# A change to a kernel

A Trainium2 kernel in raw Bass. Each change is traced through the code before it is run; then its result is given, and at the end why.

## The inputs

From the reference program:

~~~python
kernel_name = 'mk_cond_seq_d4_seqx_r2_28f49e'
~~~

The reference program's inputs, by name, type and shape:

~~~text
x: float32 [8, 512, 512]
cond_2048: float32 [8, 1024]
cond_1024: float32 [8, 512]
mask_BxS_ik0: int32 [8, 512]
mask_BxSx1_fk1: float32 [8, 512, 1]
mask_BxS_ff1: float32 [8, 512]
L0_cond_norm_scale: float32 [512]
L0_cond_norm_bias: float32 [512]
L0_cond_Wq: float32 [512, 512]
L0_cond_bq: float32 [512]
L0_cond_Wk: float32 [512, 512]
L0_cond_bk: float32 [512]
L0_cond_Wv: float32 [512, 512]
L0_cond_bv: float32 [512]
L0_cond_film_emb_W: float32 [1024, 1024]
L0_cond_film_emb_b: float32 [1024]
L0_cond_film_norm_scale: float32 [512]
L0_cond_film_norm_bias: float32 [512]
L0_cond_film_out_W: float32 [512, 512]
L0_cond_film_out_b: float32 [512]
L1_cond_ln_w: float32 [512]
L1_cond_ln_b: float32 [512]
L1_cond_Wq: float32 [512, 512]
L1_cond_bq: float32 [512]
L1_cond_Wk: float32 [512, 512]
L1_cond_bk: float32 [512]
L1_cond_Wv: float32 [512, 512]
L1_cond_bv: float32 [512]
L1_cond_W_emb: float32 [1024, 1024]
L1_cond_b_emb: float32 [1024]
L1_cond_ln2_w: float32 [512]
L1_cond_ln2_b: float32 [512]
L1_cond_W_out: float32 [512, 512]
L1_cond_b_out: float32 [512]
L2_cond_norm_w: float32 [512]
L2_cond_norm_b: float32 [512]
L2_cond_q_w: float32 [512, 512]
L2_cond_q_b: float32 [512]
L2_cond_k_w: float32 [512, 512]
L2_cond_k_b: float32 [512]
L2_cond_v_w: float32 [512, 512]
L2_cond_v_b: float32 [512]
L2_cond_emb_w: float32 [1024, 1024]
L2_cond_emb_b: float32 [1024]
L2_cond_sb_norm_w: float32 [512]
L2_cond_sb_norm_b: float32 [512]
L2_cond_out_w: float32 [512, 512]
L2_cond_out_b: float32 [512]
L3_cond_norm1_g: float32 [512]
L3_cond_norm1_b: float32 [512]
L3_cond_norm2_g: float32 [512]
L3_cond_norm2_b: float32 [512]
L3_cond_Wx: float32 [1024, 512]
L3_cond_bx: float32 [1024]
L3_cond_Wz: float32 [1024, 512]
L3_cond_bz: float32 [1024]
L3_cond_Wf: float32 [512, 1024]
L3_cond_bf: float32 [512]
L3_cond_Wada: float32 [1536, 1024]
L3_cond_bada: float32 [1536]
L3_cond_Wc1: float32 [1024, 1024]
L3_cond_bc1: float32 [1024]
L3_cond_Wc2: float32 [1024, 1024]
L3_cond_bc2: float32 [1024]
L3_cond_Wdbc1: float32 [96, 1024]
L3_cond_Wdt1: float32 [1024, 64]
L3_cond_bdt1: float32 [1024]
L3_cond_Alog1: float32 [1024, 16]
L3_cond_Dp1: float32 [1024]
L3_cond_Wdbc2: float32 [96, 1024]
L3_cond_Wdt2: float32 [1024, 64]
L3_cond_bdt2: float32 [1024]
L3_cond_Alog2: float32 [1024, 16]
L3_cond_Dp2: float32 [1024]
~~~

## The kernel

This version passes the check below. Parts that the changes do not touch are left out, as marked.

~~~python
import concourse.bass as bass
from concourse import mybir
from contextlib import ExitStack
F32 = mybir.dt.float32
I32 = mybir.dt.int32
ALU = mybir.AluOpType
ACT = mybir.ActivationFunctionType
AX = mybir.AxisListType
P = 128
B = 8
T = 512
D = 512
E = 1024
N = 16
R = 64
TT = T // P
DT = D // P
ET = E // P
# ... lines 19 to 21 left out
NW, NB, BQ, BK, FS, FH, N2W, N2B = range(8)
G2, B2, BX, BC, BZ, BDT, DPC = 0, 4, 8, 16, 32, 40, 56
class Stages:
    def __init__(self, plan):
        self.plan, self.first, self.by, self.per = plan, {}, [], {}
# ... lines 27 to 32 left out
    def full(self, b, name, k=0):
        return (b + 1) * self.n + self.first[name] + k + 1
    def drained(self, b, name, k=0):
        at = self.first[name] + k
        engine = self.by[at]
        return engine, (b + 1) * self.per[engine] + self.by[: at + 1].count(engine)
    def before(self, b, name, k, ring):
        at = self.first[name] + k - ring
# ... lines 41 to 45 left out
def absent(stages, eng, semaphore, by, b, first, n=1):
    plan = stages.plan
    at = [i[0] for i in plan].index(first)
# ... lines 49 to 51 left out
    before = (b + 1) * count(plan) + count(plan[:at])
    if not isinstance(before, int) or before > 0:
        eng.wait_ge(semaphore, before)
    eng.sem_inc(semaphore, count(plan[at:at + n]))
# ... lines 56 to 65 left out
def prologue(nc, sems, d, mod_all, banks):
    with ExitStack() as ctx:
        sb = lambda n, s, t=F32: ctx.enter_context(nc.sbuf_tensor("pro_" + n, s, t))
        sem = lambda n: sems.take("pro_" + n)
        cond = sb("cond", [B, E])
        ident = sb("ident", [P, P])
        silu_t = sb("silu_t", [P, ET, B])
        w_mod = [sb(f"w_mod{i}", [P, ET, 512]) for i in range(2)]
        cols = sb("cols", [P, 3, 8 * DT])
        raw = sb("raw", [P, 2 * DT, B])
# ... lines 76 to 88 stand in the diff
            @block.sync
            def _(sp):
                sp.dma_start(cond[:, :], d["cond"]).then_inc(loaded, 16)
                sp.dma_start(ident[:, :], d["ident"]).then_inc(loaded, 16)
                sp.dma_start(cols[:, :, :], d["att_cols"]).then_inc(loaded, 16)
                sp.dma_start(ada_bias[:, :, :].rearrange("b r n -> b (r n)"),
                             d["ada_rows"].broadcast_to([B, 5 * D])).then_inc(loaded, 16)
                sp.dma_start(wz[:, :, :], d["wz"].rearrange("(k p) n -> p k n", p=P)).then_inc(loaded, 16)
                for i, (w, c0) in enumerate(pieces):
                    if i >= 2:
# ... lines 99 to 115 stand in the diff
                for i in range(2):
                    sp.wait_ge(stored[i], 128)
            @block.scalar
            def _(act):
                act.wait_ge(loaded, 80)
                act.activation(cond[:, :], cond[:, :], ACT.Silu).then_inc(silu_ready, 1)
            @block.tensor
            def _(pe):
                pe.wait_ge(silu_ready, 1)
                for k in range(ET):
                    last = pe.transpose(banks[0][:, k * B:(k + 1) * B], cond[:, k * P:(k + 1) * P], ident[0:B, 0:B])
                last.then_inc(silu_t_full, 1)
                pe.wait_ge(silu_t_ready, 1)
                for i in range(9):
# ... lines 130 to 146 stand in the diff
                        i = s * 8 + m
                        if i >= 2:
# ... lines 149 to 163 stand in the diff
                def step(ins):
                    ins.then_inc(mod_step, 1)
                    steps[0] += 1
                    dve.wait_ge(mod_step, steps[0])
                dve.wait_ge(silu_t_full, 1)
                dve.tensor_copy(silu_t[:, :, :].rearrange("p k b -> p (k b)"), banks[0][:, 0:ET * B]
# ... lines 170 to 193 stand in the diff
                step(dve.tensor_tensor(ada_bias[:, 1, :], ada_bias[:, 1, :], ada[:, 0, :], ALU.add))
                step(dve.tensor_tensor(ada[:, 0, :], ada[:, 1, :], ada_bias[:, 0, :], ALU.mult))
                step(dve.tensor_copy(ada[:, 1, :], ada_bias[:, 1, :]))
                dve.sem_inc(ada_ready, 1)
# ... lines 198 to 208 stand in the diff
    dh = D // H
    linear = layer < 2
    if linear:
# ... lines 212 to 217 left out
    def bank_of(name, k):
        if linear:
            return banks[(st.first[name] + k) % 8]
        return banks[(4 if name in ("V", "YT", "K", "Q") else 0) + k]
    pre = f"l{layer}_"
# ... lines 223 to 225 left out
    with ExitStack() as ctx:
        sb = lambda n, s, t=F32: ctx.enter_context(nc.sbuf_tensor(pre + n, s, t))
        sem = lambda n: sems.take(pre + n)
        w = [sb(f"w{i}", [P, DT, D]) for i in range(4)]
        cols = sb("cols", [P, 8 * DT])
        rows = sb("rows", [P, 3, D])
        ident = sb("ident", [P, P])
        block_mask = sb("block_mask", [P, P])
        minus_half = sb("minus_half", [P, TT])
        keep_in = sb("keep_in", [P, B * TT], I32 if layer == 0 else F32)
# ... lines 236 to 240 left out
        xn = sb("xn", [P, TT, D])
        xn_t = sb("xn_t", [P, DT, T])
        k_t = sb("k_t", [P, DT, T])
        v_tm = sb("v_tm", [P, TT, D])
# ... lines 245 to 255 left out
        if linear:
            k_tm, q_tm, y = (sb(n, [P, TT, D]) for n in ("k_tm", "q_tm", "y"))
            h_t = sb("h_t", [P, DT, T])
            attn = sb("attn", [P, DT, P])
        else:
            prob = sb("prob", [P, 2 * HG, T])
            prob_t = sb("prob_t", [P, 2, HG, TT, T])
            y_t = sb("y_t", [P, DT, T])
            y, h_t = prob[:, 0:TT, :], prob[:, TT:2 * TT, :]
            s_max = sb("s_max", [P, TT * H])
        w_loaded, const_ready, passed = sem("w_loaded"), sem("const_ready"), sem("passed")
        half_ready = sem("half_ready")
        x_loaded = [sem(f"x_loaded{j}") for j in range(2)]
        mask_loaded = [sem(f"mask_loaded{j}") for j in range(2)]
        x_stored = [sem(f"x_stored{j}") for j in range(2)]
        psum_full = sem("psum_full")
        drained = {"act": sem("act_drained"), "dve": sem("dve_drained")}
        mask_ready, stats_ready, mv_ready = sem("mask_ready"), sem("stats_ready"), sem("mv_ready")
# ... lines 274 to 290 left out
        def batches(eng, body):
            with eng.Fori(0, B // 2 - 1) as pair:
# ... lines 293 to 373 left out
        def attention_dve(dve, b):
            def scores(g):
                for i in range(HG):
# ... lines 377 to 380 left out
                    dve.sem_inc(passed, 1)
# ... lines 382 to 384 left out
            def y_copy(quad):
                dve.wait_ge(pv_done, b * NG + quad + 1)
                dve.tensor_copy(y_t[:, quad, :], banks[6 + quad % 2][:, :]).then_inc(y_drained, 1)
            scores(0)
            for g in range(TT * NG):
                if g + 1 < TT * NG:
                    scores(g + 1)
                for i in range(HG):
# ... lines 393 to 396 left out
                    dve.tensor_copy(prob_t[:, (g // TT) % 2, i, :, (g % TT) * P:(g % TT + 1) * P],
                                    banks[4 + u % 2][:, :].rearrange("p (m n) -> p m n", m=TT)).then_inc(pt_ready, 1)
# ... lines 399 to 404 left out
            for t in range(TT):
                dve.wait_ge(psum_full, st.full(b, "YT", t))
                dve.tensor_tensor(y[:, t, :].rearrange("p (h e) -> p h e", e=dh),
                                  bank_of("YT", t)[:, :].rearrange("p (h e) -> p h e", e=dh),
                                  q_sum[:, t, :].unsqueeze(2).broadcast_to([P, H, dh]), ALU.mult
                                  ).then_inc(drained["dve"], 1)
            dve.wait_ge(*wait_drained(b, "YT", TT - 1))
        with nc.Block() as block:
            @block.sync
            def _(sp):
                for j in range(2):
                    sp.sem_inc(x_stored[j], 16)
                for i in range(4):
                    sp.dma_start(w[i][:, :, :], d["att_w"][layer, i].rearrange("(k p) n -> p k n", p=P)
                                 ).then_inc(w_loaded, 16)
                sp.dma_start(cols[:, :], d["att_cols"][:, layer, :]).then_inc(w_loaded, 16)
                sp.dma_start(rows[:, :, :].rearrange("p r n -> p (r n)"),
                             d["att_rows"][layer:layer + 1, :].broadcast_to([P, 3 * D])).then_inc(w_loaded, 16)
                sp.dma_start(ident[:, :], d["ident"]).then_inc(w_loaded, 16)
                sp.dma_start(block_mask[:, :], d["block_masks"][:, 1 if dh == 64 else 0, :]).then_inc(w_loaded, 16)
                sp.dma_start(keep_in[:, :], d[f"mask{layer}_t"]).then_inc(w_loaded, 16)
                def load(b, j):
                    sp.dma_start(x[j][:, :, :], x_in[b].rearrange("(t p) n -> p t n", p=P)).then_inc(x_loaded[j], 16)
                    sp.dma_start(mask_in[j][:, :], d[f"mask{layer}"][b].broadcast_to([P, T])).then_inc(mask_loaded[j], 16)
                load(0, 0)
                load(1, 1)
                def body(b, pair, j, more):
                    if more:
                        sp.wait_ge(xb_ready, b + 1)
                        sp.sem_inc(passed, 1)
                        sp.wait_ge(mask_ready, b + 2)
                        sp.sem_inc(passed, 1)
                        load(b + 2, j)
                    sp.wait_ge(out_ready, (b + 1) * TT)
                    sp.sem_inc(passed, 1)
                    sp.dma_start(x_out[b].rearrange("(t p) n -> p t n", p=P), out[j][:, :, :]
                                 ).then_inc(x_stored[j], 16)
                with sp.Fori(0, B // 2 - 1) as pair:
                    for j in range(2):
                        body(pair * 2 + j, pair, j, True)
                for j in range(2):
                    body(B - 2 + j, B // 2 - 1, j, False)
                for j in range(2):
                    sp.wait_ge(x_stored[j], B // 2 * 16 + 16)
            @block.gpsimd
            def _(pool):
                pool.memset(minus_half[:, :], -0.5).then_inc(half_ready, 1)
                pool.wait_ge(half_ready, 1)
                pool.wait_ge(w_loaded, 9 * 16)
                def norms(b, pair, j):
                    pool.wait_ge(mv_ready, (b + 1) * TT)
                    pool.sem_inc(passed, 1)
                    pool.tensor_scalar(rstd[:, :], mv[:, :, 1], EPS, 0.0, ALU.add, ALU.add).then_inc(var_ready, 1)
                    pool.wait_ge(var_ready, b + 1)
                    pool.tensor_tensor(rstd[:, :], rstd[:, :], minus_half[:, :], ALU.pow).then_inc(rstd_ready, 1)
                    pool.wait_ge(x_stored[j], pair * 16 + 16)
                    pool.sem_inc(passed, 1)
                    pool.wait_ge(xn_ready, (b + 1) * TT)
                    pool.tensor_tensor(out[j][:, :, :], x[j][:, :, :],
                                       rows[:, 2, :].unsqueeze(1).broadcast_to([P, TT, D]), ALU.add
                                       ).then_inc(xb_ready, 1)
                def body(b, pair, j, last):
# ... lines 467 to 469 left out
                    pool.sem_inc(passed, 1)
                    pool.tensor_scalar(y_rstd[:, :], y_mv[:, :, 1], EPS, 0.0, ALU.add, ALU.add).then_inc(y_var_ready, 1)
                    pool.wait_ge(y_var_ready, b + 1)
                    pool.tensor_tensor(y_rstd[:, :], y_rstd[:, :], minus_half[:, :], ALU.pow).then_inc(y_rstd_ready, 1)
                norms(0, 0, 0)
                batches(pool, body)
            @block.scalar
            def _(act):
                act.wait_ge(w_loaded, 9 * 16)
                col = lambda v, k: cols[:, v * DT + k:v * DT + k + 1]
                def drain(b, name, k, out, func, **kw):
                    act.wait_ge(psum_full, st.full(b, name, k))
                    act.activation(out, bank_of(name, k)[:, :], func, **kw).then_inc(drained["act"], 1)
                def next_norms(b):
                    for k in range(DT):
                        drain(b, "T", k, xn_t[:, k, :], ACT.Identity, scale=col(NW, k), bias=col(NB, k))
                def next_k(b):
                    for k in range(DT):
                        drain(b, "K", k, k_t[:, k, :], ACT.Identity, bias=col(BK, k))
                def next_q(b):
                    for k in range(DT):
                        drain(b, "Q", k, q_t[:, k, :], ACT.Identity, bias=col(BQ, k))
                def next_exps(b):
                    act.wait_ge(k_max_ready, 2 * (b + 2))
                    for k in range(DT):
                        act.activation(k_t[:, k, :], k_t[:, k, :], ACT.Exp, bias=k_max[:, k:k + 1],
                                       accum_out=k_sum[:, k:k + 1]).then_inc(k_exp_ready, 1)
                    for t in range(TT):
                        act.wait_ge(q_sub_ready, (b + 1) * TT + t + 1)
                        act.activation(q_tm[:, t, :], q_tm[:, t, :], ACT.Exp).then_inc(q_exp_ready, 1)
                def body(b, pair, j, last):
# ... lines 501 to 513 left out
                    for k in range(DT):
                        drain(b, "TY", k, h_t[:, k, :], ACT.Silu,
                              scale=mod_all["gain"][:, layer, k, bass.ds(b, 1)],
                              bias=mod_all["shift"][:, layer, k, bass.ds(b, 1)])
# ... lines 518 to 530 left out
                    next_exps(-1)
                else:
                    next_q(-1)
                batches(act, body)
            @block.tensor
            def _(pe):
                pe.wait_ge(w_loaded, 9 * 16)
                wq, wk, wv, wo = w
                def next_k(b):
                    pe.wait_ge(xn_ready, (b + 2) * TT)
                    transposes(pe, b, "T", xn)
                    pe.wait_ge(*wait_drained(b, "T", DT - 1))
                    project_t(pe, b, "K", wk)
                def next_q(b):
                    if linear:
                        project(pe, b, "Q", xn_t, wq)
                    else:
                        project_t(pe, b, "Q", wq)
                def body(b, pair, j, last):
                    project(pe, b, "V", xn_t, wv)
                    if linear:
                        pe.wait_ge(k_norm_ready if layer == 0 else k_exp_ready, (b + 1) * DT)
# ... lines 553 to 557 left out
                        for g in range(DT):
                            wait_bank(pe, b, "A", g)
                            for t in range(TT):
                                k_part, v_part = (i[:, t, g * P:(g + 1) * P] for i in (k_tm, v_tm))
                                lhs_t, rhs = (v_part, k_part) if layer == 0 else (k_part, v_part)
# ... lines 563 to 586 left out
                    pe.wait_ge(*wait_drained(b, "TY", DT - 1))
                    project(pe, b, "O", h_t, wo)
                first = [i[0] for i in plan].index("T")
                absent(st, pe, psum_full, "pe", -1, plan[0][0], first)
                next_k(-1)
                absent(st, pe, psum_full, "pe", -1, "TY", 1)
                next_q(-1)
                absent(st, pe, psum_full, "pe", -1, "O", 1)
                batches(pe, body)
            @block.vector
            def _(dve):
                dve.sem_inc(mask_ready, 1)
                dve.wait_ge(w_loaded, 9 * 16)
                if layer == 0:
                    dve.tensor_scalar(keep[:, :], keep_in[:, :], 1.0, None, ALU.not_equal).then_inc(const_ready, 1)
                else:
                    dve.tensor_copy(keep[:, :], keep_in[:, :]).then_inc(const_ready, 1)
                dve.wait_ge(const_ready, 1)
                col = lambda v, k: cols[:, v * DT + k:v * DT + k + 1]
                def norm_stats(b, src, out, agg, stats_sem, agg_sem):
                    for t in range(TT):
                        dve.bn_stats(out[:, t, :], src[:, t, :]).then_inc(stats_sem, 1)
                    for t in range(TT):
                        dve.wait_ge(stats_sem, b * TT + t + 1)
                        dve.sem_inc(passed, 1)
                        dve.bn_aggr(agg[:, t, :], out[:, t, :]).then_inc(agg_sem, 1)
                def mask(b, pair, j):
                    dve.wait_ge(mask_loaded[j], pair * 16 + 16)
                    if layer == 0:
# ... lines 616 to 620 left out
                def norms(b, pair, j):
                    if linear:
                        mask(b, pair, j)
# ... lines 624 to 626 left out
                    if not isinstance(b, int) or b > 0:
                        dve.wait_ge(psum_full, st.full(b - 2, "T", DT - 1))
# ... lines 629 to 631 left out
                def next_k(b):
                    dve.wait_ge(mask_ready, b + 3)
                    for k in range(DT):
                        dve.wait_ge(psum_full, st.full(b, "K", k))
                        dve.scalar_tensor_tensor(k_t[:, k, :], bank_of("K", k)[:, :], col(BK, k), mask_add[:, :],
                                                 ALU.add, ALU.add).then_inc(drained["dve"], 1)
# ... lines 638 to 642 left out
                def next_q(b):
                    for t in range(TT):
                        dve.wait_ge(psum_full, st.full(b, "Q", t))
# ... lines 646 to 653 left out
                def body(b, pair, j, last):
# ... lines 655 to 673 left out
                    if linear:
# ... lines 675 to 681 left out
                        for g in range(DT):
                            dve.wait_ge(psum_full, st.full(b, "A", g))
                            if layer == 0:
                                ins = dve.tensor_tensor(attn[:, g, :], bank_of("A", g)[:, 0:P], block_mask[:, :],
                                                        ALU.mult)
                            else:
                                ins = dve.scalar_tensor_tensor(attn[:, g, :], bank_of("A", g)[:, 0:P],
# ... lines 689 to 713 left out
                    for t in range(TT):
                        dve.wait_ge(psum_full, st.full(b, "O", t))
# ... lines 716 to 727 left out
def ssm_layer(nc, sems, d, mod_all, banks, x_in, x_out):
# ... lines 729 to 739 left out
    GE = 4
# ... lines 741 to 744 left out
    SCANNED = 2 + GE
    BUILT = {"Z1": 0, "MX": 1, "Z0": 2}
    with ExitStack() as ctx:
        sb = lambda n, s, t=F32: ctx.enter_context(nc.sbuf_tensor("ssm_" + n, s, t))
        sem = lambda n: sems.take("ssm_" + n)
        ident = sb("ident", [P, P])
        w_ring = [sb(f"w_ring{i}", [P, DT, P]) for i in range(2)]
        w_out = sb("w_out", [P, ET, D])
        w_dbc = sb("w_dbc", [P, 2, ET, R + 2 * N])
        w_dt = sb("w_dt", [R, 2, E])
        neg_a = sb("neg_a", [P, 2, ET, N])
        bf_row = sb("bf_row", [P, D])
        ada = sb("ada", [P, 3, D])
        gate = sb("gate", [P, D])
# ... lines 759 to 761 left out
        state = [work[:, 2 + i] for i in range(2)]
        skip, xs, xn = work[:, 0], work[:, 1], work[:, 2]
        x = sb("x", [P, TT, D])
        xn_t = sb("xn_t", [P, DT, T])
        z = [sb(f"z{s}", [P, ET, T]) for s in range(2)]
        delta = sb("delta", [P, ET, T])
        soft = sb("soft", [P, 2, T])
        mx = sb("mx", [P, ET, T])
        y_sum = sb("y_sum", [P, ET, T])
        acc = sb("acc", [P, TT, GE * P])
        b_rows = sb("b_rows", [P, 2, CH, T])
        dbc_t = sb("dbc_t", [R + 2 * N, T])
        dbc_tm = sb("dbc_tm", [P, TT, R + 2 * N])
# ... lines 775 to 780 left out
        cols = mod_all["ssm_cols"]
        bzc = mod_all["bzc"]
        w_loaded, const_ready, passed = sem("w_loaded"), sem("const_ready"), sem("passed")
# ... lines 784 to 787 left out
        full = sem("full")
        drained = {"act": sem("act_drained"), "dve": sem("dve_drained")}
# ... lines 790 to 796 left out
        da_ready, dbu_ready, scanned, turned, added = sem("da_ready"), sem("dbu_ready"), sem("scanned"), sem("turned"), sem("added")
        silu_ready, gated, out_ready = sem("silu_ready"), sem("gated"), sem("out_ready")
# ... lines 799 to 816 left out
        with nc.Block() as block:
            @block.sync
            def _(sp):
                sp.dma_start(ident[:, :], d["ident"]).then_inc(w_loaded, 16)
                sp.dma_start(w_dbc[:, :, :, :], d["wdbcT"].rearrange("s (k p) n -> p s k n", p=P)).then_inc(w_loaded, 16)
                sp.dma_start(w_dt[:, :, :], d["wdtT"].rearrange("s r n -> r s n")).then_inc(w_loaded, 16)
                sp.dma_start(neg_a[:, :, :, :].rearrange("p s k n -> p (s k n)"), d["alog"]).then_inc(w_loaded, 16)
                sp.dma_start(bf_row[:, :], d["bf_row"].broadcast_to([P, D])).then_inc(w_loaded, 16)
                def load_x(b):
                    sp.dma_start(x[:, :, :], x_in[b].rearrange("(t p) n -> p t n", p=P)).then_inc(x_loaded, 16)
                    sp.dma_start(ada[:, :, :].rearrange("p r n -> p (r n)"),
                                 d["ada_d"][bass.ds(b, 1), :].broadcast_to([P, 3 * D])).then_inc(ada_loaded, 16)
                def store_resid(b):
                    sp.wait_ge(resid_ready, (b + 1) * 3)
                    sp.sem_inc(passed, 1)
                    sp.dma_start(d["resid_d"][b].rearrange("(t p) n -> p t n", p=P), x[:, :, :]
                                 ).then_inc(resid_stored, 16)
                def store_b(b, s, count):
                    sp.wait_ge(*wait_drained(b, f"DBC{s}", 0))
                    sp.sem_inc(passed, 1)
# ... lines 837 to 889 left out
            def _(pool):
# ... lines 891 to 900 left out
                def norms(b):
                    rsqrt(b, mv, rstd, mv_ready, var_ready, rstd_ready)
                    rsqrt(b, mv2, rstd2, mv2_ready, var2_ready, rstd2_ready)
                    rows = lambda row: row.unsqueeze(1).broadcast_to([P, TT, D])
# ... lines 905 to 928 left out
                def body(b, first, last):
                    pool.wait_ge(resid_ready, (b + 1) * 3)
                    pool.wait_ge(full, st.full(b - 1, "T", DT - 1))
                    direction(b, 0)
                    if not last:
# ... lines 934 to 936 left out
                        pool.wait_ge(full, st.full(b, "T", DT - 1))
# ... lines 938 to 942 left out
            def _(act):
                act.wait_ge(w_loaded, 5 * 16)
                flat = neg_a[:, :, :, :].rearrange("p s k n -> p (s k n)")
                act.activation(flat, flat, ACT.Exp).then_inc(const_ready, 1)
                act.wait_ge(const_ready, 1)
                act.activation(flat, flat, ACT.Copy, scale=-1.0).then_inc(const_ready, 1)
                act.wait_ge(const_ready, 2)
                def drain(b, name, k, out, func, bank=None, **kw):
                    act.wait_ge(full, st.full(b, name, k))
# ... lines 952 to 958 left out
                def drain_tile(b, name, m, j, following):
# ... lines 960 to 966 left out
                    else:
                        drain(b, name, m, out, ACT.Identity, bank=j, bias=bias)
# ... lines 969 to 972 left out
                def norms(b):
                    for k in range(DT):
                        drain(b, "T", k, xn_t[:, k, :], ACT.Identity, scale=cols[:, G2 + k:G2 + k + 1],
                              bias=cols[:, B2 + k:B2 + k + 1])
                def softplus(index, direct=False):
                    for m in range(ET):
                        i = index * ET + m
                        act.wait_ge(soft_in, i + 1)
                        act.activation(soft[:, m % 2, :], soft[:, m % 2, :], ACT.Exp).then_inc(soft_out, 1)
                        act.wait_ge(soft_out, 2 * i + 1)
                        act.activation(soft[:, m % 2, :], soft[:, m % 2, :], ACT.Ln, bias=1.0).then_inc(soft_out, 1)
                        if direct:
                            act.activation(y_sum[:, m, :], z[0][:, m, :], ACT.Copy,
                                           scale=cols[:, DPC + m:DPC + m + 1]).then_inc(u_used[0], 1)
                def unit(b, s, g, name, following=None):
                    def part(i):
                        for j in range(2):
                            for r in range(2):
                                n = i * 4 + (2 * j + r)
                                rate = slice(n, n + 1) if isinstance(n, int) else bass.ds(n, 1)
                                for e in range(GE):
                                    at = (b * STEPS + (s * 2 + g) * N + n) * GE + e
                                    act.wait_ge(scanned, SCANNED - 2 + at + 1)
                                    act.activation(banks[e % 2][:, :], delta[:, g * GE + e, :], ACT.Exp,
                                                   scale=neg_a[:, s, g * GE + e, rate]).then_inc(da_ready, 1)
                            if name:
                                drain_tile(b, name, i * 2 + j, j, following)
                    act.wait_ge(delta_ready, (b * 2 + s + 1) * ET)
                    if name == "Z1":
# ... lines 1002 to 1010 left out
                def deltas(b, sums):
                    sums()
                    if not isinstance(b, int) or b >= 0:
# ... lines 1014 to 1021 left out
                def body(b, first, last):
                    act.wait_ge(dbu_ready, SPARE + b * STEPS)
                    unit(b, 0, 0, "Z1", "MX")
                    act.wait_ge(full, st.full(b, "Y00", 0))
                    unit(b, 0, 1, "MX", None if last else "Z0")
                    act.wait_ge(*wait_drained(b, "MX", ET - 1))
                    for m in range(ET):
                        act.activation(mx[:, m, :], mx[:, m, :], ACT.Silu).then_inc(silu_ready, 1)
# ... lines 1030 to 1045 left out
            def _(pe):
                pe.sem_inc(turned, 1)
                pe.wait_ge(w_loaded, 5 * 16)
# ... lines 1049 to 1051 left out
                def products(b, name, k, pairs, rows_out=P):
# ... lines 1053 to 1056 left out
                    last.then_inc(full, 1)
                def norms(b):
                    pe.wait_ge(xn2_ready, (b + 2) * TT)
                    for k in range(DT):
# ... lines 1061 to 1063 left out
                        last.then_inc(full, 1)
# ... lines 1065 to 1186 left out
            def _(dve):
# ... lines 1188 to 1191 left out
                def norms(b, between=lambda: None):
# ... lines 1193 to 1204 left out
                    for t in range(TT):
                        dve.wait_ge(xn_ready, b * TT + t + 1)
                        dve.tensor_tensor(xs[:, t, :], xs[:, t, :], ada[:, 0, :], ALU.mult).then_inc(xs_ready, 1)
                    for t in range(TT):
                        dve.wait_ge(xs_ready, b * 2 * TT + t + 1)
                        dve.tensor_tensor(xs[:, t, :], xs[:, t, :], ada[:, 1, :], ALU.add).then_inc(xs_ready, 1)
# ... lines 1211 to 1213 left out
                    for t in range(TT):
                        dve.wait_ge(stats2_ready, b * TT + t + 1)
                        dve.sem_inc(passed, 1)
# ... lines 1217 to 1222 left out
                def dbc(b, s, stored):
                    dve.wait_ge(full, st.full(b, f"DBC{s}", 0))
# ... lines 1225 to 1227 left out
                def dbc_turned(b, s):
                    dve.wait_ge(full, st.full(b, f"TC{s}", 0))
                    dve.tensor_copy(dbc_tm[:, :, :].rearrange("p t n -> p (t n)"),
                                    bank_of(f"TC{s}", 0)[:, 0:TT * 96]).then_inc(drained["dve"], 1)
                def direct():
                    for m in range(ET):
                        dp = cols[:, DPC + ET + m:DPC + ET + m + 1]
                        dve.scalar_tensor_tensor(y_sum[:, m, :], z[1][:, m, :], dp, y_sum[:, m, :],
                                                 ALU.mult, ALU.add).then_inc(u_used[1], 1)
                def softplus(b, s, index):
# ... lines 1238 to 1241 left out
                    for m in range(ET):
                        dve.wait_ge(full, st.full(b, f"DL{s}", m))
# ... lines 1244 to 1251 left out
                        dve.tensor_scalar(soft[:, m % 2, :], delta[:, m, :], SP_CAP, None, ALU.min
# ... lines 1253 to 1255 left out
                def output(b, t):
# ... lines 1257 to 1259 left out
                    dve.wait_ge(full, st.full(b, f"O{t}", 0))
# ... lines 1261 to 1263 left out
                    dve.tensor_tensor(x[:, t, :], x[:, t, :], soft[:, t % 2, :], ALU.add).then_inc(out_ready, 1)
                def unit(b, s, g, first=False):
                    order = slice(None, None, -1 if s else 1)
                    def scan(step, j):
                        dve.wait_ge(dbu_ready, SPARE + step + 1)
                        for e in range(GE):
                            dve.wait_ge(da_ready, step * GE + e + 1)
                            dve.tensor_tensor_scan(state[j][:, e, order], banks[e % 2][:, order],
                                                   d_bu[j][:, e, order], 0.0, ALU.mult, ALU.add
                                                   ).then_inc(scanned, 1)
                    def add(step, n):
                        start = isinstance(n, int) and n == 0
                        for t in range(TT):
                            dve.wait_ge(turned, 1 + step * TT + t + 1)
                            at = slice(n + R + N, n + R + N + 1) if isinstance(n, int) else bass.ds(n + (R + N), 1)
                            c = dbc_tm[:, t, at]
                            if start:
                                ins = dve.tensor_scalar(acc[:, t, :], banks[2 + t][:, :], c, None, ALU.mult)
                            else:
                                dve.wait_ge(added, step * TT + t + 1)
                                ins = dve.scalar_tensor_tensor(acc[:, t, :], banks[2 + t][:, :], c, acc[:, t, :],
                                                               ALU.mult, ALU.add)
                            ins.then_inc(added, 1)
# ... lines 1287 to 1289 left out
                    add(base, 0)
                    if (s, g) == (0, 0):
                        for n in range(2, N, 2):
                            scan(base + n, 0)
                            add(base + n - 1, n - 1)
# ... lines 1295 to 1312 left out
                def sums(b, s, g):
                    for e in range(GE):
                        dve.wait_ge(full, st.full(b, f"Y{s}{g}", e))
                        dve.tensor_tensor(y_sum[:, g * GE + e, :], bank_of(f"Y{s}{g}", e)[:, :],
                                          y_sum[:, g * GE + e, :], ALU.add).then_inc(drained["dve"], 1)
                def gating(b, g):
                    dve.wait_ge(*wait_drained(b, f"Y1{g}", GE - 1))
                    for m in range(g * GE, (g + 1) * GE):
                        dve.wait_ge(silu_ready, b * ET + m + 1)
# ... lines 1322 to 1367 left out
def program(nc, d, out):
    with ExitStack() as ctx:
        banks = [ctx.enter_context(nc.psum_tensor(f"bank{i}", [P, 512], F32)) for i in range(8)]
        sb = lambda n, s: ctx.enter_context(nc.sbuf_tensor(n, s, F32))
        mod_all = {"gain": sb("gain", [P, 3, DT, B]), "shift": sb("shift", [P, 3, DT, B]),
                   "ssm_cols": sb("ssm_cols", [P, 72]), "bzc": sb("bzc", [P, 16])}
# ... lines 1374 to 1395 left out
def kernel(**inputs):
# ... lines 1397 to 1400 left out
    col = lambda a: a.reshape(-1, P).T
# ... lines 1402 to 1450 left out
~~~

## The check

Each version is built for the chip and then run in the instruction-level simulator with its race detector on. The run must end, and the outputs must be finite and agree with the reference within bounds. A version can fail by a data race, a semaphore race, a deadlock, NaN or inf, wrong values, a read of memory that it has not written, or a refusal by the build. The simulator fills memory that was never written with NaN and refuses most reads of bytes that still belong to an earlier tile.

## Change 1, to the kernel above

~~~diff
--- before.py
+++ after.py
@@ -76,13 +76,17 @@
         ada_bias = sb("ada_bias", [B, 5, D])
         ada = sb("ada", [B, 3, D])
         wz = sb("wz", [P, ET, D])
-        wc = sb("wc", [P, ET, E])
+        wc = [sb(f"wc{s}", [P, ET, E]) for s in range(2)]
+        rows = [sb(f"rows{i}", [B, 512]) for i in range(2)]
+        bias_row = sb("bias_row", [1, 2, E])
         fused = [sb(f"fused{i}", [P, D]) for i in range(2)]
         loaded, stored = sem("loaded"), [sem(f"stored{i}") for i in range(2)]
         w_loaded = [sem(f"w_loaded{i}") for i in range(2)]
         wc_loaded, silu_ready, silu_t_full, silu_t_ready = sem("wc"), sem("silu"), sem("silu_t_full"), sem("silu_t")
         full, drained, mod_step, ada_ready = sem("full"), sem("drained"), sem("mod_step"), sem("ada_ready")
         fused_full, fused_ready = sem("fused_full"), sem("fused_ready")
+        cols_full, cols_read = sem("cols_full"), sem("cols_read")
+        bias_full, bias_ready, bias_cols = sem("bias_full"), sem("bias_ready"), sem("bias_cols")
         pieces = [(d["mod_w"][l], 512 * h) for l in range(3) for h in range(2)]
         pieces += [(d["ada_wT"], 512 * h) for h in range(3)]
         with nc.Block() as block:
@@ -99,17 +103,15 @@
                         sp.wait_ge(full, i - 1)
                     sp.dma_start(w_mod[i % 2][:, :, :], w[:, c0:c0 + 512].rearrange("(k p) n -> p k n", p=P)
                                  ).then_inc(w_loaded[i % 2], 16)
-                sp.dma_start(wc[:, :, :], d["wcT"][0].rearrange("(k p) n -> p k n", p=P)).then_inc(wc_loaded, 16)
+                for s in range(2):
+                    sp.dma_start(wc[s][:, :, :], d["wcT"][s].rearrange("(k p) n -> p k n", p=P)
+                                 ).then_inc(wc_loaded, 16)
                 for s in range(2):
                     for m in range(DT * 2):
                         i = s * 8 + m
                         sp.wait_ge(fused_ready, i + 1)
                         sp.dma_start(d["wzc"][s, (m // 2) * P:(m // 2 + 1) * P, (m % 2) * 512:(m % 2 + 1) * 512],
                                      fused[i % 2][:, :]).then_inc(stored[i % 2], 16)
-                    if s == 0:
-                        sp.wait_ge(fused_full, 9)
-                        sp.dma_start(wc[:, :, :], d["wcT"][1].rearrange("(k p) n -> p k n", p=P)
-                                     ).then_inc(wc_loaded, 16)
                 sp.wait_ge(ada_ready, 1)
                 sp.dma_start(d["ada_d"], ada[:, :, :].rearrange("b r n -> b (r n)")).then_inc(loaded, 16)
                 sp.wait_ge(loaded, 96)
@@ -130,17 +132,18 @@
                     pe.wait_ge(w_loaded[i % 2], 16 * (i // 2 + 1))
                     if i >= 2:
                         pe.wait_ge(drained, i - 1)
-                    bank = banks[1 + i % 2]
-                    if i < 6:
+                    for k in range(ET):
+                        last = pe.matmul(banks[1 + i % 2][0:B, :], silu_t[:, k, :], w_mod[i % 2][:, k, :],
+                                         start=(k == 0), stop=(k == ET - 1))
+                    last.then_inc(full, 1)
+                    if 1 <= i <= 6:
+                        pe.wait_ge(drained, i)
+                        if i >= 3:
+                            pe.wait_ge(cols_read, i - 2)
                         for m in range(4):
-                            for k in range(ET):
-                                last = pe.matmul(bank[:, m * B:(m + 1) * B], w_mod[i % 2][:, k, m * P:(m + 1) * P],
-                                                 silu_t[:, k, :], start=(k == 0), stop=(k == ET - 1))
-                    else:
-                        for k in range(ET):
-                            last = pe.matmul(bank[0:B, :], silu_t[:, k, :], w_mod[i % 2][:, k, :],
-                                             start=(k == 0), stop=(k == ET - 1))
-                    last.then_inc(full, 1)
+                            last = pe.transpose(banks[6 + (i - 1) % 2][:, m * B:(m + 1) * B],
+                                                rows[(i - 1) % 2][:, m * P:(m + 1) * P], ident[0:B, 0:B])
+                        last.then_inc(cols_full, 1)
                 for s in range(2):
                     pe.wait_ge(wc_loaded, 16 * (s + 1))
                     for m in range(8):
@@ -149,15 +152,22 @@
                             pe.wait_ge(fused_ready, i - 1)
                         for k in range(ET):
                             last = pe.matmul(banks[3 + i % 2][:, :], wz[:, k, (m // 2) * P:(m // 2 + 1) * P],
-                                             wc[:, k, (m % 2) * 512:(m % 2 + 1) * 512],
+                                             wc[s][:, k, (m % 2) * 512:(m % 2 + 1) * 512],
                                              start=(k == 0), stop=(k == ET - 1))
                         last.then_inc(fused_full, 1)
+                    for h in range(2):
+                        if s == 1:
+                            pe.wait_ge(bias_ready, h + 1)
+                        for k in range(ET):
+                            last = pe.matmul(banks[1 + h][0:1, :], mod_all["ssm_cols"][:, BZ + k:BZ + k + 1],
+                                             wc[s][:, k, h * 512:(h + 1) * 512], start=(k == 0), stop=(k == ET - 1))
+                        last.then_inc(bias_full, 1)
+                pe.wait_ge(bias_ready, 4)
+                for s in range(2):
                     for m in range(ET):
-                        for k in range(ET):
-                            last = pe.matmul(banks[5][:, s * 8 + m:s * 8 + m + 1], wc[:, k, m * P:(m + 1) * P],
-                                             mod_all["ssm_cols"][:, BZ + k:BZ + k + 1],
-                                             start=(k == 0), stop=(k == ET - 1))
-                    last.then_inc(fused_full, 1)
+                        last = pe.transpose(banks[5][:, s * ET + m:s * ET + m + 1],
+                                            bias_row[:, s, m * P:(m + 1) * P], ident[0:1, 0:1])
+                last.then_inc(bias_cols, 1)
             @block.vector
             def _(dve):
                 steps = [0]
@@ -170,24 +180,31 @@
                                 ).then_inc(silu_t_ready, 1)
                 dve.wait_ge(loaded, 80)
                 col = lambda l, v: cols[:, l, v * DT:(v + 1) * DT].unsqueeze(2).broadcast_to([P, DT, B])
-                for l in range(3):
-                    for h, v in ((0, FS), (1, FH)):
-                        i = 2 * l + h
-                        dve.wait_ge(full, i + 1)
-                        ins = dve.tensor_tensor(raw[:, h * DT:(h + 1) * DT, :],
-                                                banks[1 + i % 2][:, 0:DT * B].rearrange("p (m b) -> p m b", b=B),
-                                                col(l, v), ALU.add)
-                        ins.then_inc(drained, 1)
-                        dve.wait_ge(drained, i + 1)
+                def modulation(i):
+                    l, h = i // 2, i % 2
+                    dve.wait_ge(cols_full, i + 1)
+                    dve.tensor_tensor(raw[:, h * DT:(h + 1) * DT, :],
+                                      banks[6 + i % 2][:, 0:DT * B].rearrange("p (m b) -> p m b", b=B),
+                                      col(l, (FS, FH)[h]), ALU.add).then_inc(cols_read, 1)
+                    dve.wait_ge(cols_read, i + 1)
+                    if h == 0:
+                        return
                     gain, shift = mod_all["gain"][:, l, :, :], mod_all["shift"][:, l, :, :]
                     step(dve.tensor_scalar(raw[:, 0:DT, :], raw[:, 0:DT, :], 1.0, None, ALU.add))
                     step(dve.tensor_tensor(gain, raw[:, 0:DT, :], col(l, N2W), ALU.mult))
                     step(dve.tensor_tensor(shift, raw[:, 0:DT, :], col(l, N2B), ALU.mult))
                     step(dve.tensor_tensor(shift, shift, raw[:, DT:2 * DT, :], ALU.add))
-                for h in range(3):
-                    dve.wait_ge(full, 7 + h)
-                    dve.tensor_tensor(ada[:, h, :], banks[1 + (6 + h) % 2][0:B, :], ada_bias[:, 2 + h, :], ALU.add
-                                      ).then_inc(drained, 1)
+                for i in range(9):
+                    dve.wait_ge(full, i + 1)
+                    if i < 6:
+                        if i >= 2:
+                            dve.wait_ge(cols_full, i - 1)
+                        dve.tensor_copy(rows[i % 2][:, :], banks[1 + i % 2][0:B, :]).then_inc(drained, 1)
+                    else:
+                        dve.tensor_tensor(ada[:, i - 6, :], banks[1 + i % 2][0:B, :], ada_bias[:, i - 4, :], ALU.add
+                                          ).then_inc(drained, 1)
+                    if 1 <= i <= 6:
+                        modulation(i - 1)
                 dve.wait_ge(drained, 9)
                 step(dve.tensor_scalar(ada[:, 1, :], ada[:, 1, :], 1.0, None, ALU.add))
                 step(dve.tensor_tensor(ada_bias[:, 1, :], ada_bias[:, 1, :], ada[:, 1, :], ALU.mult))
@@ -198,11 +215,15 @@
                 for s in range(2):
                     for m in range(8):
                         i = s * 8 + m
-                        dve.wait_ge(fused_full, s * 9 + m + 1)
+                        dve.wait_ge(fused_full, i + 1)
                         if i >= 2:
                             dve.wait_ge(stored[i % 2], 16 * (i // 2))
                         dve.tensor_copy(fused[i % 2][:, :], banks[3 + i % 2][:, :]).then_inc(fused_ready, 1)
-                dve.wait_ge(fused_full, 18)
+                    for h in range(2):
+                        dve.wait_ge(bias_full, s * 2 + h + 1)
+                        dve.tensor_copy(bias_row[:, s, h * 512:(h + 1) * 512], banks[1 + h][0:1, :]
+                                        ).then_inc(bias_ready, 1)
+                dve.wait_ge(bias_cols, 1)
                 dve.tensor_tensor(mod_all["bzc"][:, :], banks[5][:, 0:16], mod_all["ssm_cols"][:, BC:BC + 16], ALU.add)
 def attention_layer(nc, sems, d, mod_all, banks, layer, x_in, x_out):
     H = (16, 8, 16)[layer]
~~~

### Trace

1. The diff, hunk by hunk.
 - Declarations: `wc` becomes two buffers [P, ET, E]; new `rows` x2 [8, 512], `bias_row` [1, 2, 1024]; five new semaphores.
 - Sync: both `wcT` halves are loaded in one loop on `wc_loaded`; the second load behind `sp.wait_ge(fused_full, 9)` goes.
 - PE first loop: all nine pieces give [8, 512] in banks 1/2; transposes of `rows` go to banks 6/7 with `cols_full`.
 - PE second loop: `wc[s]`; bias products into row 0 of banks 1/2, then 16 transposes into bank 5, `bias_cols`.
 - DVE first loop: copies to `rows`, `modulation(i)` reads banks 6/7 and increments `cols_read`.
 - DVE second loop: `fused_full` count is now i + 1; `bias_row` copies; final wait on `bias_cols`.

2. Space. Per partition in the prologue: cond 4096, ident 512, silu_t 256, w_mod 32768, cols 384, raw 256, ada_bias 10240, ada 6144, wz 16384, wc 65536, rows 4096, bias_row 8192, fused 4096, which is 152960 bytes. The printed `mod_all` tiles add 1120. That is far below about 208 KiB. The total number of semaphores depends on `sems.take`, whose lines are left out.

3. PE loop against DVE loop, first trips. i = 0: PE fills bank 1, `full` = 1; DVE copies to rows[0], `drained` = 1. i = 1: PE fills bank 2, `full` = 2, waits `drained` >= 1, transposes rows[0] into bank 6, `cols_full` = 1. DVE copies bank 2 to rows[1], `drained` = 2, then modulation(0) waits `cols_full` >= 1 and reads bank 6. i = 2: PE waits `drained` >= 1, fills bank 1, then waits `drained` >= 2 and transposes rows[1] into bank 7.
 Middle trip i = 3: PE waits `drained` >= 2, fills bank 2, waits `drained` >= 3 and `cols_read` >= 1, transposes rows[0] into bank 6. DVE had rewritten rows[0] at i = 2 only after `cols_full` >= 1, so the earlier transposes had read it.
 Last transpose i = 6: `drained` >= 6, `cols_read` >= 4, rows[1] into bank 7, `cols_full` = 6. DVE at i = 6 has raised `drained` to 7 before modulation(5) waits 6. Neither side waits for something behind its own wait, so no cycle arises here.

4. Are the transposes legal and laid out right? `rows[...][:, m*P:(m+1)*P]` is [8, 128], identity `ident[0:B, 0:B]` is [8, 8], output [128, 8] at columns m*8. That is the layout the removed matmuls produced, and the DVE still reads it as "(m b)". All are fp32 and each output is within one bank. Each transpose may clear the written bits of the bank, but nothing accumulates in banks 6/7, so no sum is lost.

5. Is `raw` reused safely? modulation(2) rewrites raw[:, 0:4] after the four `step` calls of modulation(1), each waited for by `dve.wait_ge(mod_step, steps[0])`. The add into raw is itself followed by `dve.wait_ge(cols_read, i + 1)`. Closed by those two waits.

6. ada pieces: i = 6, 7, 8 use `ada_bias[:, i - 4, :]`, indices 2, 3, 4, as `2 + h` did before. `dve.wait_ge(drained, 9)` still stands ahead of the reads of ada. The w_mod reload guard `sp.wait_ge(full, i - 1)` still counts one per piece.

7. Sync queue and `wc_loaded`. The new loop issues
 `sp.dma_start(wc[s][:, :, :], ...).then_inc(wc_loaded, 16)` for s = 0 and s = 1 with no wait between. PE does `pe.wait_ge(wc_loaded, 16 * (s + 1))`, so it waits for 16 before reading wc[0]. Could that 16 be made up of increments from both loads?
 Each DMA spreads over up to 16 SDMA engines, each posting its own +1. The DMA page of the Trainium skill states that two DMAs in flight on one semaphore can fill the count jointly, and that issue from one engine gives no completion order. For example, 10 engines of load 0 and 6 of load 1 make 16, while six engines' part of wc[0] has not landed. PE then multiplies with missing rows.
 Does anything else order them? The second load has no dependency on the PE wait. Before the change, `sp.wait_ge(fused_full, 9)` held load 1 until PE had passed its wait for 16 and used wc; that line is removed. Other waits between, such as `fused_ready`, come after both issues in the sync stream. So the wait for 16 can be met by different increments.

8. Do other shared semaphores of the prologue have the same form? `loaded` is waited for at 80, the sum of its five loads, and the sixth increment follows `ada_ready`. `w_loaded[i % 2]` is split by slot and its next load follows `full`. `stored` is split likewise. Only `wc_loaded` now has an intermediate threshold with two loads open.

9. Bias products. lhsT `mod_all["ssm_cols"][:, BZ + k:BZ + k + 1]` is [128, 1], rhs [128, 512], output [1, 512] in one bank: legal. Bank 1 was last read by the DVE for piece 8, bank 2 for piece 7. PE at i = 7 of the fused loop waits `fused_ready` >= 6, which the DVE raises only after `drained` >= 9, so both banks are free. For s = 1, `bias_ready` >= h + 1 frees bank 1 + h.
 The DVE takes `bias_full` 1, 2 for s = 0 and 3, 4 for s = 1, matching PE's order. PE for s = 1, m = 0 needs `fused_ready` >= 7, already available. No cycle.

10. Final transposes: `pe.wait_ge(bias_ready, 4)` covers all four copies of `bias_row`; input [1, 128], identity [1, 1], output [128, 1] at column s*8 + m of bank 5. The DVE reads columns 0 to 15 after `bias_cols` >= 1. The values equal the former column products. The `fused_full` total is now 16 and every remaining waiter uses i + 1. The load of ssm_cols is in left out lines; the removed matmuls read it in this block too.

11. Weighing. Space, banks, shapes, arithmetic and the new handshakes hold as printed. The one fault is the wait `wc_loaded` >= 16 with two loads outstanding on that semaphore. The unordered increments exist on every schedule, whereas stale wc[0] data appears only on some. The forecast is that the detector reports a semaphore race in the prologue. The residual doubt is whether it treats both loads from one queue as completing in order.

Verdict before the run: it fails with a semaphore race (chance of passing: 13 in 100).

### Result

The version failed with a semaphore race.

~~~text
SemaphoreRace: PE (I-268) waits for semaphore $106 pro_wc >= 16, which can be met by SP (I-90) (incremented it to 16) and also by SP (I-91) (incremented it to 32): on hardware the wait may pass after either.
~~~

## Trying a fix

Step 7 already names this fault. The message's I-90 and I-91 are the sync engine's two `wcT` loads, whose full increments bring `pro_wc` to 16 and 32; I-268 is the PE wait for 16. A repair must count both loads before either buffer is read. Waiting for 32 does so without another semaphore.

~~~diff
--- before.py
+++ after.py
@@ -146,5 +146,5 @@
                         last.then_inc(cols_full, 1)
                 for s in range(2):
-                    pe.wait_ge(wc_loaded, 16 * (s + 1))
+                    pe.wait_ge(wc_loaded, 32)
                     for m in range(8):
                         i = s * 8 + m
~~~

The value 32 is the sum of both loads, and no third increment of `wc_loaded` exists, so the wait cannot pass on a mixture. Both loads are issued before the sync engine waits for `fused_ready`, so no cycle arises. The second trip's wait is already met. No space or semaphore is added. The remaining risk is a fault in the new transposes or bias products that the first message hid; their counts and banks hold as printed. Chance of passing: 90 in 100.

The patched version passed the check.

The run confirms that waiting for 32 clears the race and that no second fault was hidden; the patched version was not run on a chip. It cures the fault but orders more than needed: the products on `wc[0]` now wait for `wc[1]` too, which gives up their overlap with the second load. "A repair must count both loads before either buffer is read" is false: one semaphore per load would also do.

## Why change 1 failed

A threshold below the total proves one load only when the other load's increment is ordered after the wait, or after the increments that the wait counts. Change 1 leaves neither order, and so the message says that either load can meet the wait; before the change `sp.wait_ge(fused_full, 9)` held the second load until PE had passed the wait. The Trainium skill's page "DMA: Bandwidth & Descriptors" agrees. On a chip, PE could multiply with parts of `wc[0]` not landed; that harm was not run.

The trace in hindsight. The forecast was right. Step 7 decided it, by asking who can supply the 16 and finding the removed `fused_full` wait. The space sum recounts to 152960 bytes, and the handshake counts of step 3 hold. Step 9 has one false phrase: it says `fused_ready` >= 7 is "already available" at s = 1, m = 0. PE's last wait on it, at i = 7, guarantees only 6; the seventh comes from a DVE copy that does not depend on a later PE step, so the conclusion of no cycle stands. The result settles step 11's doubt: one issuing queue does not make the two loads count as ordered. Steps 2 and 10 left the semaphore total and the load of `ssm_cols` to left-out lines; the patched version adds no semaphore and passes.

To carry over. When a buffer is doubled and the wait before its second load is dropped, check whether that wait also kept two DMA increments of one semaphore apart. With both loads in flight, either give each buffer its own semaphore, or wait for the full total and give up the early start.
